# A change to a kernel

A Trainium2 kernel in raw Bass. Each change is traced through the code before it is run; then its result is given, and at the end why.

## The inputs

The reference program's inputs, by name, type and shape:

~~~text
x: float32 [128, 512]
src: int32 [2176]
dst: int32 [2176]
L0_gnn_W: float32 [8, 512, 64]
L0_gnn_a: float32 [8, 128, 1]
L0_ffn_r_w1: float32 [512, 128]
L0_ffn_r_b1: float32 [128]
L0_ffn_r_w2: float32 [128, 3]
L0_ffn_r_b2: float32 [3]
L0_ffn_wq0: float32 [512, 512]
L0_ffn_wk0: float32 [512, 512]
L0_ffn_wv0: float32 [512, 512]
L0_ffn_wo0: float32 [512, 512]
L0_ffn_wq1: float32 [512, 512]
L0_ffn_wk1: float32 [512, 256]
L0_ffn_wv1: float32 [512, 256]
L0_ffn_wo1: float32 [512, 512]
L0_ffn_wq2: float32 [512, 512]
L0_ffn_wk2: float32 [512, 64]
L0_ffn_wv2: float32 [512, 64]
L0_ffn_wo2: float32 [512, 512]
L1_gnn_norm1_g: float32 [512]
L1_gnn_norm1_b: float32 [512]
L1_gnn_norm2_g: float32 [512]
L1_gnn_norm2_b: float32 [512]
L1_gnn_W_conv: float32 [512, 512]
L1_gnn_b_conv: float32 [512]
L1_gnn_Wq: float32 [512, 512]
L1_gnn_Wk: float32 [512, 512]
L1_gnn_Wv: float32 [512, 512]
L1_gnn_Wo: float32 [512, 512]
L1_gnn_proj: float32 [256, 64]
L1_ffn_w_q: float32 [512, 512]
L1_ffn_keys: float32 [8, 256, 2, 32]
L1_ffn_weight_down_embed: float32 [2048, 512]
L1_ffn_weight_up_embed: float32 [2048, 512]
L2_gnn_virt_h: float32 [1, 512]
L2_gnn_virt_edge_index: int32 [2, 1]
L2_gnn_Wq: float32 [512, 512]
L2_gnn_Wk: float32 [512, 512]
L2_gnn_Wv: float32 [512, 512]
L2_gnn_bn_gamma: float32 [512]
L2_gnn_bn_beta: float32 [512]
L2_ffn_gate_Wk: float32 [512, 512]
L2_ffn_gate_bk: float32 [512]
L2_ffn_expert_queries: float32 [8, 512]
L2_ffn_Wqkv: float32 [8, 1536, 512]
L2_ffn_bqkv: float32 [8, 1536]
L2_ffn_Wo: float32 [8, 512, 512]
L2_ffn_bo: float32 [8, 512]
L2_ffn_g1: float32 [8, 512]
L2_ffn_be1: float32 [8, 512]
L2_ffn_W1: float32 [8, 64, 512]
L2_ffn_bf1: float32 [8, 64]
L2_ffn_W2: float32 [8, 512, 64]
L2_ffn_bf2: float32 [8, 512]
L2_ffn_g2: float32 [8, 512]
L2_ffn_be2: float32 [8, 512]
L3_gnn_W1: float32 [512, 512]
L3_gnn_b1: float32 [512]
L3_gnn_W2: float32 [512, 512]
L3_gnn_b2: float32 [512]
L3_gnn_W3: float32 [512, 512]
L3_gnn_b3: float32 [512]
L3_ffn_router_w: float32 [512, 8]
L3_ffn_router_b: float32 [8]
L3_ffn_Wi: float32 [8, 512, 2048]
L3_ffn_Wh: float32 [8, 512, 2048]
L3_ffn_b: float32 [8, 2048]
L3_ffn_Wo: float32 [8, 512, 512]
L3_ffn_bo: float32 [8, 512]
~~~

## The kernel

This version passes the check below. Parts that the changes do not touch are left out, as marked.

~~~python
from contextlib import ExitStack
import concourse.bass as bass
from concourse import mybir
F32 = mybir.dt.float32
BF16 = mybir.dt.bfloat16
I32 = mybir.dt.int32
U32 = mybir.dt.uint32
ALU = mybir.AluOpType
ACT = mybir.ActivationFunctionType
AX = mybir.AxisListType
P = 128
D = 512
CH = D // P
H = 8
DH = D // H
# ... lines 16 to 25 left out
E = 8
# ... lines 27 to 29 left out
BV, BO, G1, BE1, G2 = range(5)
N1G, N1B, N2G, N2B, BCONV, BNG, BNB, GATEB, GCNB1, GCNB2 = range(10)
DENSE_USED = {
    "l0_W": ("gqa_k_projected", 1),
    "perf_wq": ("perf_qk_projected", 1), "perf_wk": ("perf_qk_projected", 1), "perf_wv": ("perf_v_projected", 1),
# ... lines 35 to 41 stand in the diff
SLOTS = 6
STEPS = {
    "gat_tensor_steps": [("gat_h_projected", 1), ("edges_counted", 1), ("gat_s_transposed", 1),
                         ("gat_scored", 1), ("gat_prob_transposed", 2), ("gat_attended", 1)],
    "gat_vector_steps": [("one_hot_ready", 2), ("gat_s_ready", 2), ("gat_a_used", 1), ("gat_lr_ready", 2),
# ... lines 47 to 59 left out
                         ("perf_kmax_ready", 1), ("perf_kmax_rows_ready", 1), ("perf_bias_ready1", 1),
                         ("perf_qmax_ready", 1), ("perf_bias_ready0", 1), ("perf_features_ready", 2),
                         ("perf_kv_ready", 2), ("perf_q_t_ready0", 1), ("perf_ctx_ready", 1), ("perf_ctx_t_ready0", 1)],
    "gps_scalar_steps": [("perf_v_ready", 1), ("perf_exp_ready", 2), ("conv_h_ready", 1), ("perf_kv_ready_act", 2),
# ... lines 64 to 73 stand in the diff
                            ("lstm_gated_t_ready", 1)],
}
STEP_BASE = {}
for _semaphore, _steps in STEPS.items():
# ... lines 78 to 81 left out
def build(nc, A, out):
    ctx = ExitStack()
    signals = {}
    def sig(name):
        name = STEP_BASE.get(name, (name, 0))[0]
        if name not in signals:
            signals[name] = ctx.enter_context(nc.semaphore(name))
        return signals[name]
    def at(name, value):
        return sig(name), STEP_BASE.get(name, (name, 0))[1] + value
    with ctx:
        def sb(name, shape, dt=F32):
            return ctx.enter_context(nc.sbuf_tensor(name, shape, dt))
        ps = ctx.enter_context(nc.psum_tensor("ps", [P, 8, 512], F32))
# ... lines 96 to 104 left out
        attn_a = erows[:, 0, 0:2, :]
        cols = sb("cols", [P, 10, CH])
        proj_t = sb("proj_t", [P, PERF_M])
        keys_t = sb("keys_t", [P, 2, KEYS])
# ... lines 109 to 114 stand in the diff
        router_b = sb("router_b", [P, E])
        lstm_b = sb("lstm_b", [P, E * 16])
        lstm_hb = sb("lstm_hb", [P, E * 16])
        lstm_bo = sb("lstm_bo", [E, D])
        ident = sb("ident", [P, P])
# ... lines 120 to 139 left out
        y_t = sb("y_t", [P, CH, P])
        z_t = sb("z_t", [P, CH, P])
# ... lines 142 to 147 left out
        ctxv = sb("ctxv", [P, D])
# ... lines 149 to 177 left out
        small = sb("small", [P, 32])
# ... lines 179 to 187 left out
        gate8 = sb("gate8", [P, E])
# ... lines 189 to 215 left out
        def matrix(name, n=D):
            return slot(name)[:, 0:CH * n].rearrange("p (c n) -> p c n", c=CH)
# ... lines 218 to 221 left out
        hd = ctxv[:, :].rearrange("p (g a d) -> p g a d", g=4, a=2)
# ... lines 223 to 234 left out
        def ctx_half(copy, a):
            r = slice(DH * a, DH * a + DH)
            pt = ps[r, a, 0:CH * PERF_N].rearrange("p (c n) -> p c n", c=CH)
            copy(x1_t[r, :, 0:PERF_N], pt)
            return copy(x1_t[r, :, PERF_N:P], pt[:, :, PERF_N - 1:PERF_N].broadcast_to([DH, CH, P - PERF_N]))
# ... lines 240 to 243 left out
        def _(sp):
# ... lines 245 to 261 left out
            def load_l2_rows(e, u):
                sp.dma_start(erows[:, u], A["l2_rows"][e].rearrange("(a r) n -> a r n", a=1)
                             .broadcast_to([P, 5, D])).then_inc(sig(f"l2_rows_landed{u}"), 16)
# ... lines 265 to 278 left out
            sp.dma_start(cols[:], A["cols"]).then_inc(sig("params_landed"), 16)
# ... lines 280 to 285 left out
            sp.dma_start(gcn_b3[:], A["gcn_b3"].broadcast_to([P, D])).then_inc(sig("late_params_landed"), 16)
            sp.dma_start(router_b[:], A["router_b"].broadcast_to([P, E])).then_inc(sig("late_params_landed"), 16)
# ... lines 288 to 346 left out
        def _(pool):
            pool.memset(ident[:], 0.0).then_inc(sig("pool_cleared"), 1)
# ... lines 349 to 401 left out
            def residual_rows(n, rows_value, u):
                pool.wait_ge(*at(f"l2_rows_landed{u}", rows_value))
                pool.tensor_tensor(erows[:, u, BO, :], erows[:, u, BO, :], y[:], ALU.add) \
# ... lines 405 to 425 left out
        def _(act):
            for tile, name in ((src_i[:], "src"), (dst_i[:], "dst")):
                act.dma_start(tile, A[name]).then_inc(sig("edges_landed"), 16)
            act.preload_act_table(ACT.Exp)
            def layer_norm_t(k):
                for half in range(2):
                    act.wait_ge(*at("y_transposed", 2 * k + half + 1))
                    last = nc.scalar.copy(y_t[:, 2 * half:2 * half + 2, :].rearrange("p c n -> p (c n)"),
                                          ps[:, 7 - half, 0:2 * P])
                last.then_inc(sig("y_t_ready"), 1)
            def exps(scores_max, done, n, scale, halves=range(2)):
                for a in halves:
                    act.wait_ge(*at(scores_max, n * 2 + (a + 1)))
                    for g in range(4):
                        s = 4 * a + g
                        last = nc.scalar.activation(prob[:, s, :], ps[:, 3 + a, g * P:(g + 1) * P], ACT.Exp,
                                                    bias=nmax_s[:, s:s + 1], scale=scale, accum_out=rsum[:, s:s + 1])
# ... lines 443 to 446 left out
            nc.scalar.copy(v[:, 0:D], bank(0)).then_inc(sig("gat_h_ready"), 1)
# ... lines 448 to 450 left out
            for h in range(H):
                if h % 4 == 0:
                    act.wait_ge(*at("gat_max_ready", h // 4 + 1))
                nc.scalar.activation(prob[:, h, :], prob[:, h, :], ACT.Exp, bias=nmax[:, h:h + 1],
                                     accum_out=rsum[:, h:h + 1]).then_inc(sig("gat_prob_ready"), 1)
            act.wait_ge(*at("gat_prob_transposed", 2))
            nc.scalar.copy(prob_t[:, 4:8, :].rearrange("p h n -> p (h n)"), bank(6)).then_inc(sig("gat_prob_t_ready1"), 1)
            act.wait_ge(*at("gat_out_ready", 1))
            nc.scalar.activation(t1[:], ctxv[:], ACT.Exp, bias=small[:, 0:1], accum_out=small[:, 1:2]) \
# ... lines 460 to 462 left out
            nc.scalar.activation(r_p[0:1, 0:3], r_p[0:1, 0:3], ACT.Exp, bias=small[0:1, 0:1], accum_out=small[0:1, 1:2]) \
# ... lines 464 to 467 left out
            for m in range(CH):
                nc.scalar.copy(gqa_wk[:, m].rearrange("p c n -> p (c n)"),
# ... lines 470 to 472 left out
            nc.scalar.copy(qk_t[:, 0:CH, :].rearrange("p c n -> p (c n)"), bank(0)).then_inc(sig("gqa_q_ready"), 1)
            exps("gqa_max_ready", "gqa_exps_ready", 0, DH ** -0.5)
            act.wait_ge(*at("gqa_prob_transposed", 2))
            nc.scalar.copy(prob_t[:, 4:8, :].rearrange("p h n -> p (h n)"), bank(7)).then_inc(sig("gqa_prob_t_ready1"), 1)
            act.wait_ge(*at("gqa_attended", 1))
            nc.scalar.copy(ctx_t[:].rearrange("p c n -> p (c n)"), bank(4)).then_inc(sig("gqa_ctx_t_ready"), 1)
# ... lines 479 to 481 left out
            for a in range(2):
                r = slice(DH * a, DH * a + DH)
                last = nc.scalar.copy(pair_v[r, :, a, 0:DH],
                                      ps[r, 1, :].rearrange("p (g a d) -> p g a d", g=4, a=2)[:, :, a, :])
            last.then_inc(sig("perf_v_ready"), 1)
            for w in (1, 0):
                act.wait_ge(*at(f"perf_bias_ready{w}", 1))
                for g in range(4):
                    last = nc.scalar.activation(wide[:, w, g * PERF_M:(g + 1) * PERF_M],
                                                ps[:, 4 + 2 * w + g // 2, (g % 2) * PERF_M:(g % 2 + 1) * PERF_M],
                                                ACT.Exp, bias=small[:, 16 + 4 * w + g:17 + 4 * w + g])
                last.then_inc(sig("perf_exp_ready"), 1)
            act.wait_ge(*at("conv_h_projected", 1))
            nc.scalar.copy(ctxv[:], bank(3)).then_inc(sig("conv_h_ready"), 1)
            act.wait_ge(*at("perf_kv_done", 1))
            for k in (1, 3):
                nc.scalar.copy(kv_sb[:, k, :], ps[:, KV_BANKS[k], 0:4 * (DH + 1)]).then_inc(sig("perf_kv_ready_act"), 1)
            act.wait_ge(*at("perf_q_transposed", 1))
            nc.scalar.copy(prob_t[:, 4:8, :].rearrange("p h n -> p (h n)"), bank(5)).then_inc(sig("perf_q_t_ready1"), 1)
            act.wait_ge(*at("conv_mixed", 1))
            for c in range(CH):
                last = nc.scalar.activation(ctx_t[:, c, :], ps[:, 3, c * P:(c + 1) * P], ACT.Relu,
                                            bias=cols[:, BCONV, c:c + 1])
            last.then_inc(sig("conv_t_ready"), 1)
            act.wait_ge(*at("perf_ctx_transposed", 1))
            ctx_half(nc.scalar.copy, 1).then_inc(sig("perf_ctx_t_ready1"), 1)
# ... lines 508 to 515 left out
            act.preload_act_table(ACT.Exp)
            def diagonal(k):
                act.wait_ge(*at("peer_inv_ready", k + 1))
                if k:
                    act.wait_ge(*at("peer_head_added", 2 * k))
                nc.scalar.mul(x1_t[:, 1, :], ident[:], pickinv[:, 2 * k + 1:2 * k + 2]).then_inc(sig("peer_diag_ready1"), 1)
            for k in range(H // 2):
                for h in (2 * k, 2 * k + 1):
# ... lines 524 to 531 stand in the diff
            nc.scalar.copy(qk_t[:, 0:CH, :].rearrange("p c n -> p (c n)"), bank(0)).then_inc(sig("exph_q_ready"), 1)
            for a in range(2):
                act.wait_ge(*at("exph_clipped", a + 1))
                nc.scalar.activation(prob[:, 4 * a:4 * a + 4, :], prob[:, 4 * a:4 * a + 4, :], ACT.Exp,
                                     scale=DH ** -0.5).then_inc(sig("exph_exp_ready"), 1)
            act.wait_ge(*at("exph_v_projected", 1))
            nc.scalar.copy(heads_v[:, :, 0:DH], bank_heads(2)).then_inc(sig("exph_v_ready"), 1)
            layer_norm_t(5)
            def q_bias(n):
                act.wait_ge(*at("l2_qk_projected", n * 2 + 1))
                for c in range(CH):
                    last = nc.scalar.activation(qk_t[:, c, :], ps[:, 0, c * P:(c + 1) * P], ACT.Identity,
                                                bias=bqk[:, bass.ds(n * 8 + c, 1)])
                last.then_inc(sig("l2_q_ready"), 1)
            def prob_t_copy(n):
                act.wait_ge(*at("l2_prob_transposed", n * 2 + 2))
                nc.scalar.copy(prob_t[:, 4:8, :].rearrange("p h n -> p (h n)"), bank(6)).then_inc(sig("l2_prob_t_ready1"), 1)
            def expert_act(n, b, has_next, has_second):
                act.wait_ge(*at("l2_attended", n + 1))
                nc.scalar.copy(ctx_t[:].rearrange("p c n -> p (c n)"), bank(b)).then_inc(sig("l2_ctx_t_ready"), 1)
# ... lines 552 to 557 left out
                nc.scalar.copy(x1_t[:].rearrange("p c n -> p (c n)"), bank(7)).then_inc(sig("l2_x1_t_ready"), 1)
                act.wait_ge(*at("l2_h1_projected", n + 1))
                nc.scalar.activation(h1_t[0:F2, :], ps[0:F2, 7, 0:P], ACT.Gelu, bias=bf1[:, bass.ds(n, 1)]) \
                    .then_inc(sig("l2_h1_ready"), 1)
                if has_next and not has_second:
                    prob_t_copy(n + 1)
                act.wait_ge(*at("l2_h2_projected", n + 1))
                nc.scalar.activation(h2[:], bank(7), ACT.Gelu).then_inc(sig("l2_h2_ready"), 1)
                if has_second:
# ... lines 567 to 580 stand in the diff
            with act.Fori(0, E // 2 - 1) as i:
                for u in range(2):
                    expert_act(i * 2 + u, 7, True, True)
            expert_act(E - 2, 7, True, False)
            expert_act(E - 1, 0, False, False)
            layer_norm_t(6)
            for k in range(3):
                act.wait_ge(*at("gcn_h_projected", 2 * k + 1))
                nc.scalar.copy(ctxv[:, 0:D // 2], ps[:, 0, 0:D // 2]).then_inc(sig("gcn_h_ready0"), 1)
                if k < 2:
                    act.wait_ge(*at("gcn_mixed", 2 * k + 1))
                    for c in range(2):
                        last = nc.scalar.activation(z_t[:, c, :], ps[:, 1, c * P:(c + 1) * P], ACT.Relu,
                                                    bias=cols[:, GCNB1 + k, c:c + 1])
# ... lines 595 to 597 left out
            nc.scalar.activation(gate8[:], gated[:], ACT.Exp, bias=small[:, 0:1]).then_inc(sig("router_exp_ready"), 1)
            def lstm_act(n):
                for j, (tile, bias, scale, first) in enumerate((
# ... lines 601 to 605 left out
                    for c in range(CH):
                        last = nc.scalar.activation(tile[:, c, :], ps[:, j, c * P:(c + 1) * P], ACT.Tanh,
                                                    bias=bias[:, bass.ds(n * 16 + (first + c), 1)], scale=scale)
                    last.then_inc(sig("l3_gate_ready"), 1)
                act.wait_ge(*at("l3_cell_ready", n + 1))
                nc.scalar.activation(prob_t[:, 4:8, :].rearrange("p c n -> p (c n)"), t1[:], ACT.Tanh, scale=0.5) \
# ... lines 612 to 615 left out
        def _(pe):
            def weights(name):
                pe.wait_ge(*at(f"dense_landed{DENSE.index(name) % SLOTS}", landed[name]))
            def keep_clock(b, times=8):
                for _ in range(times):
                    pe.matmul(ps[:, b, 3 * P:4 * P], ident[:], ident[:], start=True, stop=True)
            def layer_norm_transpose(k):
                for half in range(2):
                    pe.wait_ge(*at("y_ready", 2 * k + half + 1))
                    for c in range(2):
                        f = (2 * half + c) * P
                        last = pe.transpose(ps[:, 7 - half, c * P:(c + 1) * P], y[:, f:f + P], ident[:])
# ... lines 628 to 634 left out
            def project_t(b, in_t, w, chunks=CH, first=0, n=P):
                for m in range(chunks):
                    for c in range(CH):
                        last = pe.matmul(ps[:, b, m * n:(m + 1) * n], w[:, c, (first + m) * P:(first + m + 1) * P],
                                         in_t[:, c, 0:n], start=(c == 0), stop=(c == CH - 1))
                return last
# ... lines 641 to 648 left out
            def transpose_half(ready, done, n, a, b):
                pe.wait_ge(*at(ready, n * 2 + (a + 1)))
                for g in range(4):
                    last = pe.transpose(ps[:, b, g * P:(g + 1) * P], prob[:, 4 * a + g, :], ident[:])
# ... lines 653 to 662 left out
            def residual_first(banks, updated):
                pe.wait_ge(*at("x_updated", updated))
                for half, b in enumerate(banks):
                    pe.matmul(ps[:, b, 0:D // 2], ident[:], x[:, half * D // 2:(half + 1) * D // 2], start=True, stop=False)
# ... lines 667 to 672 left out
            def residual_quarters(banks, updated):
                pe.wait_ge(*at("x_updated", updated))
                for c, b in enumerate(banks):
                    pe.matmul(ps[:, b, 0:P], ident[:], x[:, c * P:(c + 1) * P], start=True, stop=False)
            def residual_transposed(banks, first):
                for c, b in enumerate(banks):
                    pe.wait_ge(*at("bn_out_ready", first + c + 1))
                    pe.matmul(ps[:, b, 0:P], z_t[:, c, :], ident[:], start=False, stop=True) \
                        .then_inc(sig("residual_summed"), 1)
            def transpose_rows(b, rows):
                for c in range(CH):
                    last = pe.transpose(ps[:, b, c * P:(c + 1) * P], rows[:, c * P:(c + 1) * P], ident[:])
                return last
            pe.wait_ge(*at("const_ready", 3))
            keep_clock(6, times=9)
            layer_norm_transpose(0)
            pe.wait_ge(*at("y_t_ready", 1))
            weights("l0_W")
            last = project(0, y_t, matrix("l0_W"))
# ... lines 692 to 697 left out
            keep_clock(7, times=7)
            pe.wait_ge(*at("gat_s_ready", 2))
            pe.transpose(ps[0:40, 1, 0:P], s_cat[:], ident[:]).then_inc(sig("gat_s_transposed"), 1)
            keep_clock(7, times=6)
# ... lines 702 to 705 left out
            keep_clock(7, times=21)
# ... lines 707 to 737 left out
            pe.transpose(ps[:, 5, 0:P], cnt_sd[:], ident[:]).then_inc(sig("counts_transposed"), 1)
            keep_clock(1, times=9)
            pe.wait_ge(*at("y_t_ready", 2))
            def project_copied(b, w, copied):
                for m in range(CH):
                    pe.wait_ge(*at(copied, m + 1))
                    for c in range(CH):
                        last = pe.matmul(ps[:, b, m * P:(m + 1) * P], w[:, m, c, :], y_t[:, c, :],
# ... lines 746 to 749 left out
            pe.transpose(ps[:, 6, 0:P], mean_ds[:], ident[:])
            pe.transpose(ps[:, 6, P:2 * P], gcn_ds[:], ident[:]).then_inc(sig("adjacency_transposed"), 1)
            project_copied(1, gqa_wk, "gqa_wk_copied").then_inc(sig("gqa_k_projected"), 1)
            pe.wait_ge(*at("gqa_wv_landed", 16))
            project_term(2, y_t, gqa_wv, 0)
# ... lines 755 to 757 left out
            for c in range(1, CH):
                last = project_term(2, y_t, gqa_wv, c)
            last.then_inc(sig("gqa_v_projected"), 1)
            keep_clock(0, times=2)
            for a in range(2):
                transpose_half("gqa_prob_ready", "gqa_prob_transposed", 0, a, 5 + 2 * a)
                keep_clock(0, times=2)
# ... lines 765 to 770 left out
            keep_clock(7, times=7)
# ... lines 772 to 774 left out
            weights("perf_wq")
            project_t(0, y_t, matrix("perf_wq"))
            weights("perf_wk")
            project_t(3, y_t, matrix("perf_wk")).then_inc(sig("perf_qk_projected"), 1)
            pe.wait_ge(*at("perf_rows_ready", 1))
            weights("perf_wv")
            project(1, x1_t, matrix("perf_wv")).then_inc(sig("perf_v_projected"), 1)
# ... lines 782 to 794 left out
            pe.transpose(ps[0:4, 2, P:2 * P], small[:, 4:8], ident[:]).then_inc(sig("perf_kmax_transposed"), 1)
            performer_products(0)
            pe.wait_ge(*at("perf_kmax_rows_ready", 1))
            pe.matmul(ps[:, 2, 2 * P:2 * P + 4], perf_r[:].rearrange("g a n -> g (a n)"), ident[0:4, 0:4],
                      start=True, stop=True).then_inc(sig("perf_kmax_spread"), 1)
            pe.wait_ge(*at("bn_out_ready", CH))
            weights("conv")
            project(3, z_t, matrix("conv")).then_inc(sig("conv_h_projected"), 1)
# ... lines 803 to 812 left out
            for g in range(4):
                for m in range(2):
                    s = 2 * g + m
                    last = pe.transpose(ps[:, 4 + s // 4, s % 4 * P:(s % 4 + 1) * P],
                                        wide[:, 0, g * PERF_M + m * P:g * PERF_M + (m + 1) * P], ident[:])
# ... lines 818 to 820 left out
            for c in range(CH):
                last = pe.matmul(ps[:, 3, c * P:(c + 1) * P], ctxv[:, c * P:(c + 1) * P], mean_sd[:],
# ... lines 823 to 834 left out
            keep_clock(2, times=6)
            pe.wait_ge(*at("perf_ctx_ready", 1))
            for a in range(2):
                r = slice(DH * a, DH * a + DH)
                for g in range(4):
                    last = pe.matmul(ps[r, a, g * PERF_N:(g + 1) * PERF_N], ctxv[r, g * DH:(g + 1) * DH], ident[r, r],
                                     start=True, stop=True)
            last.then_inc(sig("perf_ctx_transposed"), 1)
            keep_clock(2, times=2)
            pe.wait_ge(*at("perf_ctx_t_ready0", 1))
            pe.wait_ge(*at("perf_ctx_t_ready1", 1))
            weights("perf_wo")
            for half in range(2):
                project_t(3 + 2 * half, x1_t, matrix("perf_wo"), chunks=2, first=2 * half) \
                    .then_inc(sig("perf_o_projected"), 1)
            residual_quarters((0, 1, 2, 4), 2)
            keep_clock(6, times=12)
            residual_transposed((0, 1, 2, 4), 1 * CH)
            keep_clock(6, times=7)
# ... lines 854 to 856 left out
            weights("peer_wq")
            project_t(0, y_t, matrix("peer_wq"), chunks=2).then_inc(sig("peer_q_projected"), 1)
            project_t(5, y_t, matrix("peer_wq"), chunks=2, first=2).then_inc(sig("peer_q_projected"), 1)
# ... lines 860 to 867 left out
            weights("peer_tables")
            pe.wait_ge(*at("peer_q_rest_ready", 1))
            for m in range(2):
                for c in range(CH):
                    last = pe.matmul(ps[:, 5, m * P:(m + 1) * P], peer_down[:, c, m * P:(m + 1) * P], qk_t[:, c, :],
# ... lines 873 to 881 stand in the diff
                for m in range(2):
                    last = pe.matmul(ps[:, 6 + m, 0:P], peer_pick[:, h % 4, m * P:(m + 1) * P], x1_t[:, h % 2, :],
                                     start=(h == 0), stop=(h == H - 1))
                last.then_inc(sig("peer_head_added"), 1)
            pe.wait_ge(*at("peer_weights_ready", 1))
            residual_project((0, 1), z_t, peer_up, 2)
            keep_clock(7, times=7)
# ... lines 889 to 891 left out
            weights("exph_wq")
            project_t(0, y_t, matrix("exph_wq")).then_inc(sig("exph_q_projected"), 1)
            weights("exph_wk")
            project_t(1, y_t, matrix("exph_wk")).then_inc(sig("exph_k_projected"), 1)
            weights("exph_wv")
            project_term(2, y_t, matrix("exph_wv"), 0)
            pe.wait_ge(*at("exph_q_ready", 1))
# ... lines 899 to 905 left out
            for c in range(1, CH):
                last = project_term(2, y_t, matrix("exph_wv"), c)
            last.then_inc(sig("exph_v_projected"), 1)
            pe.wait_ge(*at("exph_v_ready", 1))
# ... lines 910 to 915 left out
            keep_clock(7, times=4)
            pe.wait_ge(*at("exph_h_ready", 1))
            transpose_rows(0, ctxv).then_inc(sig("exph_h_transposed"), 1)
            residual_quarters(range(1, 5), 4)
            keep_clock(7, times=12)
            residual_transposed(range(1, 5), 2 * CH)
            keep_clock(7, times=7)
# ... lines 923 to 925 left out
            def expert_q(u, parts):
                for m in parts:
                    for c in range(CH):
                        last = pe.matmul(ps[:, 0, m * P:(m + 1) * P], l2_wqk(u)[:, c, m * P:(m + 1) * P],
                                         y_t[:, c, :], start=(c == 0), stop=(c == CH - 1))
                if m == CH - 1:
                    last.then_inc(sig("l2_qk_projected"), 1)
            def expert_k(u, parts):
                for m in parts:
                    for c in range(CH):
                        last = pe.matmul(ps[:, 1, m * P:(m + 1) * P], l2_wqk(u)[:, c, (CH + m) * P:(CH + m + 1) * P],
                                         y_t[:, c, :], start=(c == 0), stop=(c == CH - 1))
                if m == CH - 1:
                    last.then_inc(sig("l2_qk_projected"), 1)
            def expert_v(u, parts):
                for c in parts:
                    last = project_term(2, y_t, l2_wv(u), c)
                if c == CH - 1:
                    last.then_inc(sig("l2_v_projected"), 1)
            def expert_scores(n):
                pe.wait_ge(*at("l2_q_ready", n + 1))
# ... lines 947 to 965 left out
            def x1_transposes(n):
                for c in range(CH):
                    if c % 2 == 0:
                        pe.wait_ge(*at("l2_x1_ready", n * 2 + (c // 2 + 1)))
                    last = pe.transpose(ps[:, 7, c * P:(c + 1) * P], x1[:, c * P:(c + 1) * P], ident[:])
# ... lines 971 to 980 left out
            def expert_pe(n, u, it):
                expert_attend(n, 7)
                pe.wait_ge(*at(f"l2_wqk_landed{u}", it * 16 + 32))
                expert_q(u, (0,))
                expert_o(n, u, it)
                expert_q(u, (1, 2, 3))
# ... lines 987 to 992 left out
                probs_t(n + 1, (0, 1))
                pe.wait_ge(*at(f"l2_wv_landed{1 - u}", it * 16 + 16 * (u + 1)))
                expert_v(1 - u, range(CH))
                expert_scores(n + 2)
# ... lines 997 to 1012 stand in the diff
            pe.wait_ge(*at("l2_wv_landed0", 16))
            expert_v(0, (0, 1))
            pe.wait_ge(*at("gated_ready", 1))
            pe.transpose(ps[0:E, 7, 0:P], gated[:], ident[:]).then_inc(sig("gated_transposed"), 1)
            expert_v(0, (2, 3))
            pe.wait_ge(*at("gated_t_ready", 1))
            pe.matmul(bank(7), gated_t[:], be2[:], start=True, stop=True).then_inc(sig("be2_shared"), 1)
# ... lines 1020 to 1034 left out
            keep_clock(1, times=2)
            expert_o(E - 1, 1, last_pair)
            keep_clock(1, times=14)
            pe.wait_ge(*at("l2_h2_ready", E))
            x1_transposes(E - 1)
            keep_clock(1, times=3)
            expert_h1(E - 1, 1, last_pair)
            keep_clock(1, times=2)
            expert_h2(E - 1, 1)
            keep_clock(1, times=26)
# ... lines 1045 to 1047 left out
            for k in range(3):
                weights(f"gcn_w{k + 1}")
                for half in range(2):
                    for c in range(CH):
                        if k and half == 0 and c % 2 == 0:
                            pe.wait_ge(*at(f"gcn_z_ready{c // 2}", k))
                        last = pe.matmul(ps[:, 2 * half, 0:D // 2], (z_t if k else y_t)[:, c, :],
                                         matrix(f"gcn_w{k + 1}")[:, c, half * D // 2:(half + 1) * D // 2],
# ... lines 1056 to 1060 left out
                for half in range(2):
                    pe.wait_ge(*at(f"gcn_h_ready{half}", k + 1))
                    if k < 2:
                        for c in range(2):
                            last = pe.matmul(ps[:, 1 + 2 * half, c * P:(c + 1) * P],
                                             ctxv[:, (2 * half + c) * P:(2 * half + c + 1) * P], gcn_sd[:],
                                             start=True, stop=True)
                    else:
                        last = pe.matmul(ps[:, 1 + 2 * half, 0:D // 2], gcn_sd[:], ctxv[:, half * D // 2:(half + 1) * D // 2],
                                         start=False, stop=True)
                    last.then_inc(sig("gcn_mixed" if k < 2 else "residual_summed"), 1)
            keep_clock(7, times=7)
# ... lines 1073 to 1075 left out
            def lstm_gates(n, u, it, gates=range(3)):
                for j in gates:
# ... lines 1078 to 1083 left out
                    project_t(j, y_t, w, first=first).then_inc(sig("l3_gates_projected"), 1)
# ... lines 1085 to 1091 left out
            for c in range(CH):
                last = pe.matmul(ps[:, 6, 0:E], y_t[:, c, :], router_w[:, c, :], start=(c == 0), stop=(c == CH - 1))
# ... lines 1094 to 1096 left out
            pe.transpose(ps[0:E, 5, 0:P], gated[:], ident[:]).then_inc(sig("lstm_gated_transposed"), 1)
# ... lines 1098 to 1108 left out
        def _(dve):
# ... lines 1110 to 1154 left out
            def batch_norm(k, in_t, gamma, beta):
# ... lines 1156 to 1168 left out
                for c in range(CH):
                    dve.tensor_scalar(z_t[:, c, :], in_t[:, c, :], bn_scale[:, c:c + 1], bn_shift[:, c:c + 1],
                                      ALU.mult, ALU.add).then_inc(sig("bn_out_ready"), 1)
            def maxima(scored, done, n, scale):
                for a in range(2):
# ... lines 1174 to 1177 left out
                    dve.tensor_scalar(nmax_s[:, s], nmax[:, s], scale, None, ALU.mult).then_inc(sig(done), 1)
# ... lines 1179 to 1214 left out
            for k in range(2):
                dve.tensor_reduce(s_cat[:, 32 * k:32 * k + H], wide[:, k, 0:D].rearrange("p (h d) -> p h d", h=H),
                                  AX.X, ALU.add).then_inc(sig("gat_s_ready"), 1)
# ... lines 1218 to 1234 left out
            for a in range(2):
# ... lines 1236 to 1241 left out
                dve.tensor_reduce(nmax[:, s], prob[:, s, :], AX.X, ALU.max, negate=True).then_inc(sig("gat_max_ready"), 1)
# ... lines 1243 to 1251 left out
            dve.tensor_reduce(small[:, 0:1], ctxv[:], AX.X, ALU.max, negate=True).then_inc(sig("gat_out_ready"), 1)
# ... lines 1253 to 1255 left out
            dve.scalar_tensor_tensor(x[:], t1[:], small[:, 2:3], x[:], ALU.mult, ALU.add).then_inc(sig("x_updated"), 1)
# ... lines 1257 to 1262 left out
            dve.tensor_scalar(r_hcol[:], ps[:, 2, 8:9], r_b1[:], 0.0, ALU.add, ALU.max).then_inc(sig("route_hidden_ready"), 1)
# ... lines 1264 to 1288 left out
            dve.tensor_scalar(deg_col[:], deg_col[:], 1.0, None, ALU.add).then_inc(sig("gcn_deg_ready"), 1)
# ... lines 1290 to 1315 left out
            dve.tensor_copy(x1_t[:].rearrange("p c (a n) -> p c a n", a=2),
                            y_t[:, :, 0:PERF_N].unsqueeze(2).broadcast_to([P, CH, 2, PERF_N])).then_inc(sig("perf_rows_ready"), 1)
# ... lines 1318 to 1331 left out
            def row_maxima(out, w):
                dve.tensor_reduce(out, ps[:, 4 + 2 * w:6 + 2 * w, :].rearrange("p b (g m) -> p (b g) m", m=PERF_M),
                                  AX.X, ALU.max).then_inc(sig("perf_kmax_ready" if w else "perf_qmax_ready"), 1)
# ... lines 1335 to 1389 left out
            def search(k):
# ... lines 1391 to 1427 left out
                for b, work, h in picks:
                    dve.wait_ge(*at("peer_exp_ready", h + 1))
# ... lines 1430 to 1441 left out
            dve.tensor_scalar(x1_t[:, 0, :], ident[:], pickinv[:, H - 2:H - 1], None, ALU.mult) \
# ... lines 1443 to 1445 left out
            for m in range(2):
                last = dve.tensor_tensor(z_t[:, m, :], ps[:, 6 + m, 0:P], x1_t[:, 2 + m, :], ALU.mult)
# ... lines 1448 to 1457 left out
            for a in range(2):
                s = slice(4 * a, 4 * a + 4)
                dve.wait_ge(*at("exph_exp_ready", a + 1))
                dve.tensor_tensor(prob_t[:, s, :], prob[:, s, :], cnt_sd[:].unsqueeze(1).broadcast_to([P, 4, P]), ALU.mult) \
# ... lines 1462 to 1465 left out
            dve.tensor_scalar(zz, num[:, :, :, DH], 1e-6, None, ALU.add)
# ... lines 1467 to 1469 left out
            for a in range(2):
                last = dve.tensor_tensor(hd[:, :, a, :], num[:, a, :, 0:DH], zz[:, a, :].unsqueeze(2).broadcast_to([P, 4, DH]),
# ... lines 1472 to 1474 left out
            dve.tensor_tensor(ctx_t[:], y_t[:], bank_chunks(0), ALU.add)
# ... lines 1476 to 1478 left out
            def top2():
                dve.max(gtop[:], gate8[:])
                settle()
                dve.max_index(gidx[:], gtop[:], gate8[:])
# ... lines 1483 to 1485 left out
            def k_bias(n):
                dve.wait_ge(*at("l2_qk_projected", n * 2 + 2))
                for c in range(CH):
                    last = dve.tensor_scalar(qk_t[:, CH + c, :], ps[:, 1, c * P:(c + 1) * P],
                                             bqk[:, bass.ds(n * 8 + (CH + c), 1)], None, ALU.add)
                last.then_inc(sig("l2_k_ready"), 1)
            def v_bias(n, u, it):
                dve.wait_ge(*at(f"l2_rows_landed{u}", it * 16 + 16))
                dve.wait_ge(*at("l2_v_projected", n + 1))
                dve.tensor_tensor(v[:, 0:D], bank(2), erows[:, u, BV, :], ALU.add).then_inc(sig("l2_v_ready"), 1)
# ... lines 1496 to 1506 left out
            def expert_dve(n, u, next_it, has_next, has_second):
# ... lines 1508 to 1512 left out
                for half in range(2):
                    r = slice(half * D // 2, (half + 1) * D // 2)
                    dve.wait_ge(*at("l2_o_projected", n * 2 + (half + 1)))
                    dve.tensor_tensor(t1[:, r], ps[:, 5 + half, 0:D // 2], erows[:, u, BO, r], ALU.add)
# ... lines 1517 to 1522 left out
                for half in (slice(0, D // 2), slice(D // 2, D)):
                    dve.scalar_tensor_tensor(x1[:, half], x1[:, half], ln_rstd[:], erows[:, u, BE1, half], ALU.mult,
                                             ALU.add).then_inc(sig("l2_x1_ready"), 1)
# ... lines 1526 to 1534 left out
                dve.tensor_tensor(t1[:], x1[:], h2[:], ALU.add)
# ... lines 1536 to 1538 left out
                dve.tensor_tensor(rg[:], ln_rstd[:], gated[:, bass.ds(n, 1)], ALU.mult)
                settle()
                dve.scalar_tensor_tensor(acc[:] if has_next else x[:], t1[:], rg[:], acc[:], ALU.mult, ALU.add) \
                    .then_inc(sig("l2_expert_added" if has_next else "x_updated"), 1)
                if has_second:
# ... lines 1544 to 1551 stand in the diff
            dve.wait_ge(*at("gate_exp_ready", 1))
            dve.reciprocal(small[:, 2:3], small[:, 1:2])
            settle()
            dve.tensor_scalar(gate8[:], gate8[:], small[:, 2:3], None, ALU.mult)
            settle()
# ... lines 1557 to 1559 left out
            dve.tensor_tensor(small[:, 4:5], gtop[:, 0:1], gtop[:, 1:2], ALU.add)
            settle()
            dve.tensor_scalar(small[:, 4:5], small[:, 4:5], 1e-9, None, ALU.add)
            dve.tensor_tensor(gated[:], gated[:], small[:, 8:16], ALU.add)
# ... lines 1564 to 1569 left out
            dve.wait_ge(*at("gated_transposed", 1))
            dve.tensor_copy(gated_t[:], ps[0:E, 7, 0:P]).then_inc(sig("gated_t_ready"), 1)
            v_bias(0, 0, 0)
            dve.wait_ge(*at("be2_shared", 1))
            dve.tensor_tensor(acc[:], x[:], bank(7), ALU.add).then_inc(sig("l2_h2_ready"), 1)
# ... lines 1575 to 1581 left out
            dve.tensor_tensor(x[:], x[:], gcn_b3[:], ALU.add).then_inc(sig("gcn_x_ready"), 1)
            settle()
            for k in range(3):
                dve.wait_ge(*at("gcn_h_projected", 2 * k + 2))
                dve.tensor_copy(ctxv[:, D // 2:], ps[:, 2, 0:D // 2]).then_inc(sig("gcn_h_ready1"), 1)
                if k < 2:
                    dve.wait_ge(*at("gcn_mixed", 2 * k + 2))
                    for c in range(2):
                        last = dve.tensor_scalar(z_t[:, 2 + c, :], ps[:, 3, c * P:(c + 1) * P],
                                                 cols[:, GCNB1 + k, 2 + c:3 + c], 0.0, ALU.add, ALU.max)
# ... lines 1592 to 1595 left out
            dve.tensor_tensor(gate8[:], ps[:, 6, 0:E], router_b[:], ALU.add)
# ... lines 1597 to 1601 left out
            dve.tensor_tensor(small[:, 4:5], gate8[:, 0:1], gate8[:, 1:2], ALU.add)
            dve.tensor_scalar(gated[:], iota_f[:, 0:E], gidxf[:, 0:1], gate8[:, 0:1], ALU.is_equal, ALU.mult)
            dve.tensor_scalar(small[:, 8:16], iota_f[:, 0:E], gidxf[:, 1:2], gate8[:, 1:2], ALU.is_equal, ALU.mult)
            settle()
            dve.reciprocal(small[:, 4:5], small[:, 4:5])
            dve.tensor_tensor(gated[:], gated[:], small[:, 8:16], ALU.add)
# ... lines 1608 to 1610 left out
            dve.tensor_scalar(gate8[:], gated[:], 0.5, None, ALU.mult)
            def lstm_cell(n, u):
                dve.wait_ge(*at("l3_gate_ready", n * 3 + 2))
                dve.scalar_tensor_tensor(t1[:], prob[:, 0:4, :].rearrange("p c n -> p (c n)"), 1.0,
                                         prob[:, 4:8, :].rearrange("p c n -> p (c n)"), ALU.add, ALU.mult) \
                    .then_inc(sig("l3_cell_ready"), 1)
                dve.wait_ge(*at("l3_cell_tanh_ready", n + 1))
                dve.scalar_tensor_tensor(h_t[u][:].rearrange("p c n -> p (c n)"),
                                         prob_t[:, 0:4, :].rearrange("p c n -> p (c n)"), 1.0,
                                         prob_t[:, 4:8, :].rearrange("p c n -> p (c n)"), ALU.add, ALU.mult) \
                    .then_inc(sig("l3_h_ready"), 1)
            def lstm_add(n, u):
                settle()
                dve.wait_ge(*at("l3_o_projected", n + 1))
                dve.scalar_tensor_tensor(acc[:], bank(3 + u), gate8[:, bass.ds(n, 1)], acc[:], ALU.mult, ALU.add) \
# ... lines 1626 to 1632 left out
            dve.tensor_tensor(acc[:], x[:], bank(7), ALU.add)
# ... lines 1634 to 1642 left out
            dve.scalar_tensor_tensor(acc[:], bank(4), gate8[:, E - 1:E], acc[:], ALU.mult, ALU.add) \
                .then_inc(sig("x_updated"), 1)
def lay_out(inputs):
    import numpy as np
    a = {k: np.asarray(v) for k, v in inputs.items()}
    def by_partition(w):
        s = w.shape
        w = w.reshape(*s[:-2], s[-2] // P, P, s[-1])
        return np.moveaxis(w, -3, -2)
    def columns(w):
        return np.moveaxis(w.reshape(*w.shape[:-1], -1, P), -1, 0)
    swap = lambda w: np.swapaxes(w, -1, -2)
    o = {"x": a["x"], "src": a["src"].reshape(P, -1), "dst": a["dst"].reshape(P, -1)}
    o["l0_W"] = by_partition(a["L0_gnn_W"].transpose(1, 0, 2).reshape(D, D))
    o["gat_a"] = a["L0_gnn_a"].reshape(H, 2, DH).transpose(1, 0, 2).reshape(2, D)
    for k in ("wq", "wk", "wv", "wo"):
        stack = np.stack([np.repeat(w.reshape(D, -1, DH), D // w.shape[1], axis=1).reshape(D, D)
                          for w in (a[f"L0_ffn_{k}{n}"] for n in range(3))])
        w = by_partition(stack)
# ... lines 1662 to 1664 left out
    o["r_w1"] = by_partition(a["L0_ffn_r_w1"])
# ... lines 1666 to 1668 left out
    o["conv"] = by_partition(a["L1_gnn_W_conv"])
    for k in ("q", "k", "v", "o"):
        o[f"perf_w{k}"] = by_partition(a[f"L1_gnn_W{k}"])
    o["proj_t"] = swap(a["L1_gnn_proj"])
    o["peer_wq"] = by_partition(a["L1_ffn_w_q"])
    o["keys_t"] = a["L1_ffn_keys"].reshape(2, 4, KEYS, 2, 32).transpose(3, 1, 4, 0, 2).reshape(2, P, 2, KEYS)
    o["peer_down"] = by_partition(swap(a["L1_ffn_weight_down_embed"]))
# ... lines 1676 to 1682 stand in the diff
    o["l2_wo"] = by_partition(swap(a["L2_ffn_Wo"]))
    o["l2_w1"] = by_partition(swap(a["L2_ffn_W1"]))
    o["l2_w2"] = np.concatenate([swap(a["L2_ffn_W2"]), a["L2_ffn_bf2"][:, None, :]], axis=1)
    o["l2_rows"] = np.stack([a["L2_ffn_bqkv"][:, 2 * D:], a["L2_ffn_bo"], a["L2_ffn_g1"], a["L2_ffn_be1"],
                             a["L2_ffn_g2"]], axis=1)
    o["bqk"] = columns(a["L2_ffn_bqkv"][:, 0:2 * D]).reshape(P, -1)
    o["bf1"] = swap(a["L2_ffn_bf1"])
    o["be2"] = a["L2_ffn_be2"]
    for n in range(3):
        o[f"gcn_w{n + 1}"] = by_partition(a[f"L3_gnn_W{n + 1}"])
    o["gcn_b3"] = a["L3_gnn_b3"].reshape(1, D)
    o["router_w"] = by_partition(a["L3_ffn_router_w"])
    o["router_b"] = a["L3_ffn_router_b"].reshape(1, E)
    o["l3_wi"] = by_partition(a["L3_ffn_Wi"])
    o["l3_wo"] = by_partition(a["L3_ffn_Wo"])
    o["lstm_b"] = columns(a["L3_ffn_b"]).reshape(P, -1)
    o["lstm_bo"] = a["L3_ffn_bo"]
    o["cols"] = columns(np.stack([a[k] for k in (
# ... lines 1701 to 1715 left out
~~~

## The check

Each version is built for the chip and then run in the instruction-level simulator with its race detector on. The run must end, and the outputs must be finite and agree with the reference within bounds. A version can fail by a data race, a semaphore race, a deadlock, NaN or inf, wrong values, a read of memory that it has not written, or a refusal by the build. The simulator fills memory that was never written with NaN and refuses most reads of bytes that still belong to an earlier tile.

## Change 1, to the kernel above

~~~diff
--- before.py
+++ after.py
@@ -35,7 +35,7 @@
     "conv": ("conv_h_projected", 1), "perf_wo": ("perf_o_projected", 2),
     "peer_wq": ("peer_q_projected", 2), "peer_tables": ("residual_summed", 8),
     "exph_wq": ("exph_q_projected", 1), "exph_wk": ("exph_k_projected", 1), "exph_wv": ("exph_v_projected", 1),
-    "gate_wk": ("gate_keys_projected", 1),
+    "gate_wk": ("gate_folded", 1),
     "gcn_w1": ("gcn_h_projected", 2), "gcn_w2": ("gcn_h_projected", 4), "gcn_w3": ("gcn_h_projected", 6),
 }
 DENSE = list(DENSE_USED)
@@ -64,10 +64,10 @@
                          ("perf_q_t_ready1", 1), ("conv_t_ready", 1), ("perf_ctx_t_ready1", 1)],
     "exph_tensor_steps": [("exph_q_projected", 1), ("exph_k_projected", 1), ("exph_scored", 2), ("exph_v_projected", 1),
                           ("exph_attended", 1), ("exph_h_transposed", 1),
-                          ("gate_keys_projected", 1), ("gate_scored", 1), ("gated_transposed", 1), ("be2_shared", 1)],
+                          ("gate_scored", 1), ("gated_transposed", 1), ("be2_shared", 1)],
     "exph_vector_steps": [("exph_k_ready", 1), ("exph_clipped", 2), ("exph_weights_ready", 2), ("exph_h_ready", 1),
                           ("gate_max_ready", 1), ("gated_ready", 1), ("gated_t_ready", 1)],
-    "exph_scalar_steps": [("exph_q_ready", 1), ("exph_exp_ready", 2), ("exph_v_ready", 1), ("gate_keys_ready", 1),
+    "exph_scalar_steps": [("exph_q_ready", 1), ("exph_exp_ready", 2), ("exph_v_ready", 1),
                           ("gate_exp_ready", 1), ("router_exp_ready", 1)],
     "router_tensor_steps": [("router_scored", 1), ("lstm_gated_transposed", 1), ("lstm_bo_shared", 1)],
     "router_vector_steps": [("lstm_hb_ready", 1), ("router_max_ready", 1), ("lstm_gated_ready", 1),
@@ -109,6 +109,7 @@
         bqk = sb("bqk", [P, E * 8])
         bf1 = sb("bf1", [F2, E])
         eq_t = sb("eq_t", [P, CH, E])
+        gate_m = sb("gate_m", [P, CH + 1, E])
         be2 = sb("be2", [E, D])
         gcn_b3 = sb("gcn_b3", [P, D])
         router_w = sb("router_w", [P, CH, E])
@@ -524,8 +525,15 @@
                     act.wait_ge(*at("peer_best_ready", h + 1))
                     nc.scalar.activation(peer_exp[:, h % 4, :], peer_all[:, h % 4, :], ACT.Exp,
                                          bias=negbest[:, h % 4:h % 4 + 1]).then_inc(sig("peer_exp_ready"), 1)
+                if k == 2:
+                    act.wait_ge(*at("gate_folded", 1))
+                    nc.scalar.copy(ctxv[0:E, :], ps[0:E, 0, :]).then_inc(sig("gate_fold_ready"), 1)
                 if k:
                     diagonal(k - 1)
+                if k == 2:
+                    act.wait_ge(*at("gate_fold_transposed", 1))
+                    nc.scalar.copy(gate_m[:].rearrange("p c e -> p (c e)"), ps[:, 0, 0:(CH + 1) * E]) \
+                        .then_inc(sig("gate_m_ready"), 1)
             diagonal(H // 2 - 1)
             layer_norm_t(4)
             act.wait_ge(*at("exph_q_projected", 1))
@@ -567,14 +575,9 @@
                     prob_t_copy(n + 1)
                     act.preload_act_table(ACT.Exp)
             q_bias(0)
-            act.wait_ge(*at("gate_keys_projected", 1))
-            for c in range(CH):
-                last = nc.scalar.activation(z_t[:, c, :], ps[:, 2, c * P:(c + 1) * P], ACT.Identity,
-                                            bias=cols[:, GATEB, c:c + 1])
-            last.then_inc(sig("gate_keys_ready"), 1)
             exps("l2_max_ready", "l2_exps_ready", 0, DH ** -0.5)
             act.wait_ge(*at("gate_max_ready", 1))
-            nc.scalar.activation(gate8[:], ps[:, 5, 0:E], ACT.Exp, bias=small[:, 0:1], scale=D ** -0.5,
+            nc.scalar.activation(gate8[:], gate8[:], ACT.Exp, bias=small[:, 0:1], scale=D ** -0.5,
                                  accum_out=small[:, 1:2]).then_inc(sig("gate_exp_ready"), 1)
             q_bias(1)
             prob_t_copy(0)
@@ -873,9 +876,25 @@
                                      start=(c == 0), stop=(c == CH - 1))
             last.then_inc(sig("peer_down_projected"), 1)
             for h in range(H):
+                if h == 0:
+                    weights("gate_wk")
+                    pe.wait_ge(*at("peer_exp_ready", 4))
+                    for c in range(CH):
+                        last = pe.matmul(ps[0:E, 0, :], eq_t[:, c, :], matrix("gate_wk")[:, c, :],
+                                         start=(c == 0), stop=(c == CH - 1))
+                    last.then_inc(sig("gate_folded"), 1)
+                if h == 2:
+                    pe.wait_ge(*at("gate_fold_ready", 1))
+                    for c in range(CH):
+                        pe.transpose(ps[:, 0, c * E:(c + 1) * E], ctxv[0:E, c * P:(c + 1) * P], ident[0:E, 0:E])
+                    for c in range(CH):
+                        last = pe.matmul(ps[:, 0, CH * E:(CH + 1) * E], cols[:, GATEB, c:c + 1].broadcast_to([P, P]),
+                                         eq_t[:, c, :], start=(c == 0), stop=(c == CH - 1))
+                    last.then_inc(sig("gate_fold_transposed"), 1)
                 if h in (2, 4):
-                    keep_clock(5, times=14 if h == 2 else 3)
+                    keep_clock(5, times=10 if h == 2 else 3)
                 if h == H - 2:
+                    pe.wait_ge(*at("gate_m_ready", 1))
                     residual_first((0, 1), 3)
                 pe.wait_ge(*at("peer_masked", h + 1))
                 pe.wait_ge(*at(f"peer_diag_ready{h % 2}", h // 2 + 1))
@@ -997,16 +1016,14 @@
             pe.wait_ge(*at("l2_wqk_landed0", 16))
             expert_q(0, range(CH))
             expert_k(0, range(CH))
-            weights("gate_wk")
-            project_t(2, y_t, matrix("gate_wk")).then_inc(sig("gate_keys_projected"), 1)
+            pe.wait_ge(*at("gate_m_ready", 1))
+            for c in range(CH):
+                last = pe.matmul(ps[:, 5, 0:E], y_t[:, c, :], gate_m[:, c, :], start=(c == 0), stop=(c == CH - 1))
+            last.then_inc(sig("gate_scored"), 1)
+            pe.wait_ge(*at("l2_wqk_landed1", 16))
+            expert_q(1, (0,))
             expert_scores(0)
-            pe.wait_ge(*at("l2_wqk_landed1", 16))
-            expert_q(1, (0, 1))
-            pe.wait_ge(*at("gate_keys_ready", 1))
-            for c in range(CH):
-                last = pe.matmul(ps[:, 5, 0:E], z_t[:, c, :], eq_t[:, c, :], start=(c == 0), stop=(c == CH - 1))
-            last.then_inc(sig("gate_scored"), 1)
-            expert_q(1, (2, 3))
+            expert_q(1, (1, 2, 3))
             expert_k(1, range(CH))
             pe.wait_ge(*at("gate_exp_ready", 1))
             probs_t(0, (0, 1))
@@ -1544,8 +1561,11 @@
                     v_bias(n + 1, 1 - u, next_it)
             k_bias(0)
             maxima("l2_scored", "l2_max_ready", 0, DH ** -0.5)
+            dve.wait_ge(*at("gate_m_ready", 1))
             dve.wait_ge(*at("gate_scored", 1))
-            dve.tensor_reduce(small[:, 2:3], ps[:, 5, 0:E], AX.X, ALU.max, negate=True)
+            dve.tensor_tensor(gate8[:], ps[:, 5, 0:E], gate_m[:, CH, :], ALU.add)
+            settle()
+            dve.tensor_reduce(small[:, 2:3], gate8[:], AX.X, ALU.max, negate=True)
             settle()
             dve.tensor_scalar(small[:, 0:1], small[:, 2:3], D ** -0.5, None, ALU.mult).then_inc(sig("gate_max_ready"), 1)
             normalise("l2_exps_ready", "l2_prob_ready", 0)
@@ -1676,7 +1696,7 @@
     o["peer_up"] = a["L1_ffn_weight_up_embed"]
     for k in ("q", "k", "v"):
         o[f"exph_w{k}"] = by_partition(a[f"L2_gnn_W{k}"])
-    o["gate_wk"] = by_partition(swap(a["L2_ffn_gate_Wk"]))
+    o["gate_wk"] = by_partition(a["L2_ffn_gate_Wk"])
     o["eq_t"] = by_partition(swap(a["L2_ffn_expert_queries"]))
     qkv = by_partition(swap(a["L2_ffn_Wqkv"]))
     o["l2_wqk"], o["l2_wv"] = qkv[..., 0:2 * D], qkv[..., 2 * D:]
~~~

### Trace

**Step 1. The diff, hunk by hunk.**
- `DENSE_USED`: the release event of the `gate_wk` slot becomes `gate_folded`.
- `STEPS`: `gate_keys_projected` and `gate_keys_ready` leave the tensor and scalar lists. The new names `gate_folded`, `gate_fold_ready`, `gate_fold_transposed`, `gate_m_ready` are in no list, so `sig` opens one semaphore for each.
- `gate_m`: new SBUF tensor [128, 5, 8] fp32, 160 bytes per partition.
- ACT, PEER loop, k == 2: bank 0 is copied to `ctxv[0:E]`, then bank 0 columns 0:40 to `gate_m`.
- ACT, expert prologue: the `z_t` key block goes; the gate Exp reads `gate8` instead of bank 5.
- PE, PEER loop: a fold into bank 0 at h == 0, transposes plus a bias product into bank 0 at h == 2, fewer `keep_clock` repeats, and a wait on `gate_m_ready` at h == 6.
- PE, expert prologue: the gate score moves up into bank 5, and `expert_q(1, (0,))` now stands before `expert_scores(0)`.
- DVE: `gate8` = bank 5 + `gate_m[:, CH]`, then the maximum.
- `lay_out`: `gate_wk` is no longer swapped.

**Step 2. Is the folded algebra the same?** Before, score[t,e] = sum over o of (sum over i of Wk[o,i]·y[t,i] + b[o])·eq[o,e].

The unswapped `gate_wk` puts Wk[cP+p, i] at [p, c, i]. The fold has stationary `eq_t[:, c, :]` [128,8] and moving [128,512], so bank 0 holds F[e,i] on 8 partitions, 512 columns, one bank. Four transposes give F[e, cP+p] at column c·8+e. The bias product has the stationary `cols[:, GATEB, c:c+1].broadcast_to([P, P])`, so every output partition gets the sum of b·eq at columns 32:40. The score sums y_t·gate_m and DVE adds column block 4. The algebra agrees.

**Step 3. Does the bias product's `start=True` spoil the transposes in bank 0?** The Trainium skill (PSUM) says that first_mm clears written-bits over the bank, not data. The four transposes are complete values and nothing accumulates onto them. They survive for the ACT copy.

**Step 4. Can the PEER loop lock up?** ACT runs exp 0, 1; exp 2, 3, diagonal(0); exp 4, 5, wait `gate_folded`, copy, diagonal(1), wait `gate_fold_transposed`, copy; exp 6, 7.

PE at h=0 needs `peer_exp_ready` 4, which ACT gives in k=1, before any new wait. PE then raises `gate_folded`. At h=2 it waits for `gate_fold_ready`, which ACT gives after exp 5. diagonal(1) needs `peer_head_added` 2, from heads 0 and 1, already issued. `gate_fold_transposed` is raised at h=2 before the head's own waits. No cycle in the printed queues; the body of `search` and its waits are left out.

**Step 5. Are bank 0, `ctxv` and `eq_t` free and filled during PEER?** PE's rewrite of bank 0 at h=2 waits for `gate_fold_ready`, which follows the ACT read. `residual_first((0, 1), 3)` at h=6 waits for `gate_m_ready`, after the second ACT read. Those pairs are ordered.

The earlier reader of the PEER query in bank 0 precedes the scores and so `peer_exp_ready` 4. The lines 860 to 867 and the wait for the `eq_t` load are left out, so those two stay open.

**Step 6. The weight slot.** If the printed dictionary order has no hidden entries, `gate_wk` is entry 11, slot 5, after `perf_wo`. `perf_o_projected` precedes the PEER loop on PE, so the load can be issued in time. The SP order is left out.

**Step 7. The gate score.** `pe.wait_ge(*at("gate_m_ready", 1))` covers the `gate_m` read. DVE waits for `gate_scored`, writes `gate8`, runs `settle()`, reduces, settles, and raises `gate_max_ready`; ACT then reads `gate8`. Removing `gate_keys_ready` takes its only wait with it. The two step lists keep their increment order: `gate_scored` follows `exph_h_transposed`, and `gate_exp_ready` follows `exph_v_ready`. No stale name is left in the printed lines.

**Step 8. What did moving `expert_q(1, (0,))` ahead of `expert_scores(0)` take away?** The new PE order is: `expert_q(0, range(CH))`, bank 0 columns 0:512; `expert_k(0, range(CH))`, bank 1; wait `gate_m_ready`; gate score in bank 5; wait `l2_wqk_landed1` 16; `expert_q(1, (0,))`; `expert_scores(0)`.

The printed body of `expert_q` contains no wait. Its m=0 trip writes `ps[:, 0, m * P:(m + 1) * P]`, that is bank 0 columns 0:128, with `start=(c == 0)`.

The reader of the first queries is ACT: `q_bias(0)` waits for `l2_qk_projected` 1, raised by the last matmul of `expert_q(0)`, then runs four activations over `ps[:, 0, c * P:(c + 1) * P]` for c = 0..3 and raises `l2_q_ready`.

PE's wait for that signal is `pe.wait_ge(*at("l2_q_ready", n + 1))` inside `expert_scores`. In the old order it stood before every `expert_q(1, ...)`. Now the m=0 part precedes it.

**Step 9. Does another wait give the same order?** `gate_m_ready` is raised by ACT in the PEER loop, long before `q_bias(0)`, and is already met. `l2_wqk_landed1` ≥ 16 is a DMA completion for the other expert's weights; it is the first load of buffer 1 and shows no tie to ACT reading bank 0. `gate_scored` is an increment by PE itself. `expert_k(0)` and four small matmuls take time but order nothing: the Trainium skill (big picture) states that engines run in parallel and meet only at semaphores.

So a PE write to bank 0 and the ACT reads of bank 0 are unordered, on the same bytes for c = 0, and on the same bank and quadrants for c = 1..3. The Trainium skill (PSUM) says that a TensorE write with a ScalarE access of one bank × quadrant collides even on disjoint columns.

**Step 10. The remaining piece.** `expert_q(1, (1, 2, 3))` and `expert_k(1, ...)` come after `expert_scores(0)`, so their order is kept.

**Step 11. Weighing.** The missing order in step 8 follows from printed lines and holds on every schedule. If the write in fact landed early, expert 0's queries would also be wrong, but the race detector should report first. The open points of step 5 are only possible faults. The forecast is a data race on PSUM bank 0 between `expert_q(1, (0,))` and `q_bias(0)`.

Verdict before the run: it fails with a data race (chance of passing: 5 in 100).

### Result

The version failed with a data race.

~~~text
PsumBankConflict: PSUM bank conflict (core 0): PE WRITE(ps) and the earlier Activation READ(ps) both use PSUM bank 0, partitions 0-31, and nothing orders them: the earlier instruction is Activation instruction #87 and engine PE is only synchronized with Activation instructions through #83.
Prior Instruction I-589 : ACT Activation out=[dt.float32@qk_t_set+384:[[1024, 128], [1, 128]]] in=[dt.float32@ps_set+384:[[4096, 128], [1, 128]], dt.float32@bqk_set+3:[[64, 128], [1, 1]], 1, 0] func=ActivationFunctionType.Identity  update:S[l2_q_ready]++1
Current Instruction I-1634 :  PE Matmult wait:S[l2_wqk_landed1]>=16 out=[dt.float32@ps_set:[[4096, 128], [1, 128]]] in=[dt.float32@y_t_set:[[512, 128], [1, 128]], dt.float32@ew_set+8192:[[16384, 128], [1, 128]]] start_tensor_calc=True stop_tensor_calc=False tile_size=(128, 128) tile_position=(0, 0) 
~~~

## Trying a fix

Steps 8 and 9 found this: PE I-1634, waiting only on `l2_wqk_landed1`, is the first matmul of `expert_q(1, (0,))`; Activation #87, I-589, is `q_bias(0)` at c = 3, offset 384. PE's knowledge ends at #83. A wait on `l2_q_ready` 1 keeps the new order.

~~~diff
--- before.py
+++ after.py
@@ -1022,4 +1022,5 @@
             last.then_inc(sig("gate_scored"), 1)
             pe.wait_ge(*at("l2_wqk_landed1", 16))
+            pe.wait_ge(*at("l2_q_ready", 1))
             expert_q(1, (0,))
             expert_scores(0)
~~~

`l2_q_ready` 1 follows all four reads of bank 0, so the write comes after them. ACT needs only `expert_q(0)` for it, so no cycle arises. The second increment needs `l2_qk_projected` 3, which PE raises after this wait, so the count is safe. The risk left is a fault hidden later, in the gate's new use of bank 5 and `gate8`; its printed waits form a chain from `gate_scored` through `gate_max_ready` to `gate_exp_ready`. Chance of passing: 90 in 100.

The patched version passed the check.

The run confirms that the added wait closes the bank conflict and that the rest of the change passes with it; the patched version was not run on a chip. The wait cures the fault and gives up only the overlap of `expert_q(1, (0,))` with `q_bias(0)`. Moving that call behind `expert_scores(0)` would also serve.

## Why change 1 failed

Before the change, `expert_scores(0)`, with its wait for `l2_q_ready`, stood before every `expert_q(1, ...)`. The change put `expert_q(1, (0,))` in front of that wait, and no other wait orders its write behind the reads of `q_bias(0)`. The read at c = 0 is on the bytes that the write takes. The read in the message, at c = 3, is on other columns; it conflicts because, by the message and the Trainium skill (PSUM), a conflict counts by bank and quadrant.

On a chip (not run) the hazard is real: the skill page says an overlapping TensorE write and ScalarE read raise `PSUM_COLLISION` and the read mostly gets wrong data. Whether the two overlap depends on timing.

The trace in hindsight. The forecast was right. Step 8 decided it, by finding the wait for `l2_q_ready` behind the new write. Step 9 closed the escape routes by testing `gate_m_ready`, `l2_wqk_landed1` and `gate_scored`, and its same-bank clause for c = 1..3 covers the pair that the message reports.

Steps 4, 5 and 6 left doors open on unprinted lines: the body of `search`, the earlier reader of bank 0, the load of `eq_t`, and the SP order. The patched version has the same fold and differs from the failing one by one wait, so the check found no fault there; that settles them for the simulator only. The trace named no second definite fault.

To carry over. When an access is moved earlier past a helper call, check whether that helper held the wait that ordered it after another engine's use of the same memory. For PSUM, compare by bank and quadrant.
